# Rebalancing the prologue: weight-splitting work moved between GPSIMD and VectorE, with reordered VectorE, GPSIMD and TensorE start-up sequences

A Trainium2 kernel in raw Bass, reviewed for correctness before it was run.

## The reference

~~~python
import numpy as np
import jax
import jax.numpy as jnp
def _softmax(x, axis=-1):
    return jax.nn.softmax(x, axis=axis)
def _gelu(x):
    return jax.nn.gelu(x, approximate=True)
def _silu(x):
    return jax.nn.silu(x)
def _sigmoid(x):
    return jax.nn.sigmoid(x)
def _layernorm(x, axis=-1, eps=1e-05):
    m = jnp.mean(x, axis=axis, keepdims=True)
    v = jnp.var(x, axis=axis, keepdims=True)
    return (x - m) / jnp.sqrt(v + eps)
def _scatter_add(tgt, idx, src, axis=0):
    return tgt.at[idx].add(src)
def _segment_sum(src, seg, n):
    return jax.ops.segment_sum(src, seg, n)
kernel_name = 'mk_prb_d1_jaxref_r8_d83dfd'
def setup_inputs(seed: int=0):
    np.random.seed(seed)
    _w = jnp.asarray
    def _L0_attn_setup():
        import jax, jax.numpy as jnp
        import numpy as np
        H = 32
        G = 8
        D = 128
        HID = 512
        THETA = 10000.0
        def _rope(x, pos):
            half = D // 2
            inv_freq = 1.0 / THETA ** (jnp.arange(0, half, dtype=jnp.float32) / half)
            ang = pos[:, None].astype(jnp.float32) * inv_freq[None, :]
            cos = jnp.cos(ang)[None, None]
            sin = jnp.sin(ang)[None, None]
            x1, x2 = (x[..., :half], x[..., half:])
            return jnp.concatenate([x1 * cos - x2 * sin, x1 * sin + x2 * cos], axis=-1)
        key = jax.random.key(seed)
        ks = jax.random.split(key, 9)
        s = 0.02
        return {'hidden_states': jax.random.normal(ks[0], (1, 256, HID), jnp.float32), 'Wq': jax.random.normal(ks[1], (HID, H * D), jnp.float32) * s, 'bq': jnp.zeros((H * D,), jnp.float32), 'Wk': jax.random.normal(ks[2], (HID, G * D), jnp.float32) * s, 'bk': jnp.zeros((G * D,), jnp.float32), 'Wv': jax.random.normal(ks[3], (HID, G * D), jnp.float32) * s, 'bv': jnp.zeros((G * D,), jnp.float32), 'Wo': jax.random.normal(ks[4], (H * D, HID), jnp.float32) * s, 'bo': jnp.zeros((HID,), jnp.float32)}
    _L0_attn_in = _L0_attn_setup()
    def _L0_ffn_setup():
        import jax, jax.numpy as jnp
        import numpy as np
        ALPHA = 32
        R = 16
        SCALING = ALPHA / R
        key = jax.random.key(seed)
        k1, k2, k3, k4 = jax.random.split(key, 4)
        B_, S, D = (4, 256, 512)
        H, r, O = (8, R, 512)
        x = jax.random.normal(k1, (B_, S, D), dtype=jnp.float32)
        A = jax.random.normal(k2, (H, r, D), dtype=jnp.float32) * 0.02
        Bm = jax.random.normal(k3, (H, O, r), dtype=jnp.float32) * 0.02
        Wr = jax.random.normal(k4, (H, D), dtype=jnp.float32) * 0.02
        br = jnp.zeros((H,), dtype=jnp.float32)
        return {'x': x, 'A': A, 'B': Bm, 'Wr': Wr, 'br': br}
    _L0_ffn_in = _L0_ffn_setup()
    _d = {'L0_attn_hidden_states': _L0_attn_in['hidden_states'], 'L0_attn_Wq': _L0_attn_in['Wq'], 'L0_attn_bq': _L0_attn_in['bq'], 'L0_attn_Wk': _L0_attn_in['Wk'], 'L0_attn_bk': _L0_attn_in['bk'], 'L0_attn_Wv': _L0_attn_in['Wv'], 'L0_attn_bv': _L0_attn_in['bv'], 'L0_attn_Wo': _L0_attn_in['Wo'], 'L0_attn_bo': _L0_attn_in['bo'], 'L0_ffn_A': _L0_ffn_in['A'], 'L0_ffn_B': _L0_ffn_in['B'], 'L0_ffn_Wr': _L0_ffn_in['Wr'], 'L0_ffn_br': _L0_ffn_in['br']}
    _x0 = _d['L0_attn_hidden_states']
    _d['L0_attn_hidden_states'] = jax.random.normal(jax.random.fold_in(jax.random.key(seed), 1), (1, 1024, 512), dtype=_x0.dtype)
    del _x0
    return _d
def reference(L0_attn_hidden_states, L0_attn_Wq, L0_attn_bq, L0_attn_Wk, L0_attn_bk, L0_attn_Wv, L0_attn_bv, L0_attn_Wo, L0_attn_bo, L0_ffn_A, L0_ffn_B, L0_ffn_Wr, L0_ffn_br):
    def _L0_attn_ref(hidden_states, Wq, bq, Wk, bk, Wv, bv, Wo, bo):
        import jax, jax.numpy as jnp
        import numpy as np
        H = 32
        G = 8
        D = 128
        HID = 512
        THETA = 10000.0
        def _rope(x, pos):
            half = D // 2
            inv_freq = 1.0 / THETA ** (jnp.arange(0, half, dtype=jnp.float32) / half)
            ang = pos[:, None].astype(jnp.float32) * inv_freq[None, :]
            cos = jnp.cos(ang)[None, None]
            sin = jnp.sin(ang)[None, None]
            x1, x2 = (x[..., :half], x[..., half:])
            return jnp.concatenate([x1 * cos - x2 * sin, x1 * sin + x2 * cos], axis=-1)
        B, S, _ = hidden_states.shape
        R = H // G
        q = hidden_states @ Wq + bq
        k = hidden_states @ Wk + bk
        v = hidden_states @ Wv + bv
        q = q.reshape(B, S, H, D).transpose(0, 2, 1, 3)
        k = k.reshape(B, S, G, D).transpose(0, 2, 1, 3)
        v = v.reshape(B, S, G, D).transpose(0, 2, 1, 3)
        pos = jnp.arange(S)
        q = _rope(q, pos)
        k = _rope(k, pos)
        qg = q.reshape(B, G, R, S, D)
        scores = jnp.einsum('bgrsd,bgtd->bgrst', qg, k) / jnp.sqrt(jnp.float32(D))
        causal = jnp.tril(jnp.ones((S, S), dtype=bool))
        scores = jnp.where(causal[None, None, None], scores, jnp.finfo(scores.dtype).min)
        probs = jax.nn.softmax(scores, axis=-1)
        ctx = jnp.einsum('bgrst,bgtd->bgrsd', probs, v)
        ctx = ctx.reshape(B, H, S, D).transpose(0, 2, 1, 3).reshape(B, S, H * D)
        return ctx @ Wo + bo
    def _L0_ffn_ref(x, A, B, Wr, br):
        import jax, jax.numpy as jnp
        import numpy as np
        ALPHA = 32
        R = 16
        SCALING = ALPHA / R
        H = A.shape[0]
        router_logits = jnp.einsum('bsd,hd->bsh', x, Wr) + br
        scores = H * jax.nn.softmax(router_logits, axis=-1)
        low = jnp.einsum('bsd,hrd->bshr', x, A)
        out = jnp.einsum('bshr,hor,bsh->bso', low, B, scores)
        return SCALING * out
    x = L0_attn_hidden_states
    xn = _layernorm(x, axis=-1)
    x = x + _L0_attn_ref(xn, L0_attn_Wq, L0_attn_bq, L0_attn_Wk, L0_attn_bk, L0_attn_Wv, L0_attn_bv, L0_attn_Wo, L0_attn_bo) + _L0_ffn_ref(xn, L0_ffn_A, L0_ffn_B, L0_ffn_Wr, L0_ffn_br)
    return x
_drawn_inputs = setup_inputs
def setup_inputs(seed=0):
    import zlib
    import numpy as np
    out = dict(_drawn_inputs(seed))
    spreads = {'L0_attn_bq': (0.0, 0.8),
     'L0_attn_bk': (0.0, 0.8),
     'L0_attn_bv': (0.0, 0.1),
     'L0_attn_bo': (0.0, 0.1),
     'L0_ffn_br': (0.0, 0.1)}
    factors = {'L0_attn_Wq': 6.127, 'L0_attn_Wk': 5.973}
    for name, (base, spread) in spreads.items():
        noise = np.random.default_rng([zlib.crc32(name.encode()), seed]).standard_normal(out[name].shape)
        drawn = base * np.exp(spread * noise) if base else spread * noise
        out[name] = jnp.asarray(drawn.astype(out[name].dtype))
    for name, factor in factors.items():
        out[name] = (out[name] * factor).astype(out[name].dtype)
    return out
~~~

## The kernel before

This version passed the check below.

Parts that the change does not touch are left out, as marked.

~~~python
from contextlib import ExitStack
import numpy as np
import concourse.bass as bass
from concourse import mybir
F32 = mybir.dt.float32
F32R = mybir.dt.float32r
ALU = mybir.AluOpType
ACT = mybir.ActivationFunctionType
AX = mybir.AxisListType
P = 128
S, HID = 1024, 512
H, G, D = 32, 8, 128
R = H // G
E, RANK = 8, 16
ER = E * RANK
KT = HID // P
NT = S // P
HALF = S // 2
BLOCKS = NT * (NT + 1) // 2
EPS = 1e-5
ROOT_SCALE = float(D) ** -0.25
FFN_SCALE = 2.0 * E
MASKED = -1e30
UNITS = 2 + R
K_UNIT, V_UNIT, Q_UNIT = 0, 1, 2
PAIR = 2
PASSES = G // PAIR
STEPS = PAIR * NT
PT_SLOTS = 3
X_TILES = 2
PRE_TURNS = NT + 1
V_TURN = 6
V_TURN_STEPS = (1, 5)
CTX_EARLY = 6
SWAP_FROM = 0
C_TAKE = 1
ROWS_BLOCK = 2
ACT_NORM = 4
SPLIT_UNITS = {2: (0, 1), 3: (2, 3), 4: (4, 5)}
SPLIT_WO = {4: 0, 5: 1, 6: 2, 7: 3}
def gap_job(ls, gap, final=False):
    gl, i = divmod(ls, NT)
    k, part = {(0, "A"): (0, 0), (0, "B"): (0, 1), (0, "C"): (1, 0),
# ... lines 44 to 46 left out
    return None if final and job[0] >= PAIR else (job, part)
def ended_job(ls, gap, final=False):
    found = gap_job(ls, gap, final)
    return found[0] if found and found[1] == 1 else None
# ... lines 51 to 66 left out
def staged_local(c, unit):
    return unit in (K_UNIT, Q_UNIT + 1)
def staged_index(it, gl, c, unit):
    half = [sum(staged_local(j, u) for u in range(UNITS)) for j in range(2)]
# ... lines 71 to 118 left out
def build(nc, x, wq, wk, wv, wo, biases, bo, cos_t, sin_t, aw, b_t, br, out):
    x_v = x.rearrange("a (n p) d -> p (a n) d", p=P)
    out_v = out.rearrange("a (n p) d -> p (a n) d", p=P)
    w_v = {K_UNIT: wk.rearrange("(k p) n -> p k n", p=P),
           V_UNIT: wv.rearrange("(k p) n -> p k n", p=P),
           Q_UNIT: wq.rearrange("(k p) n -> p k n", p=P)}
    aw_v = aw.rearrange("(k p) n -> p k n", p=P)
    with ExitStack() as ctx:
        def sb(name, shape, dt=F32):
            return ctx.enter_context(nc.sbuf_tensor(name, shape, dt))
        def ps(name, shape):
            return ctx.enter_context(nc.psum_tensor(name, shape, F32))
        def sem(name):
            return ctx.enter_context(nc.semaphore(name))
# ... lines 133 to 209 left out
        lowT_done = sem("lowT_done")
        turn_lo = sem("turn_lo")
        masked = sem("masked")
        max_done = sem("max_done")
# ... lines 214 to 238 left out
        def split_dst(gl, c, unit):
            if unit == K_UNIT:
                return kT_hi[:, half_slot(gl, c), :], kT_lo[:, half_slot(gl, c), :]
            h = unit - Q_UNIT
            return qT_hi[:, h, c * HALF:(c + 1) * HALF], qT_lo[:, h, c * HALF:(c + 1) * HALF]
        @block.sync
        def _(sp):
            def load_unit(g, u):
                view = w_v[min(u, Q_UNIT)]
                col = g * (R * D) + (u - Q_UNIT) * D if u >= Q_UNIT else g * D
                sp.dma_start(w_stage[:, u % 2], view[:, :, bass.ds(col, D)]).then_inc(w_loaded[u % 2], 16)
            def load_wo(g, h):
# ... lines 251 to 282 left out
            with sp.Fori(0, PASSES - 1) as it:
                one_pass(it, False)
            one_pass(PASSES - 1, True)
            for i in range(NT):
# ... lines 287 to 289 left out
        @block.gpsimd
        def _(pool):
            def split_unit(it, gl, u):
                n = it * (UNITS * PAIR) + UNITS * gl + u
                pool.wait_ge(w_hi_done, n + 1)
                pool.tensor_tensor(w_lo[:, u], w_stage[:, u % 2], w_hi[:, u].bitcast(F32),
                                   ALU.subtract).then_inc(w_split, 1)
            def split_wo(it, gl, h):
                n = it * (R * PAIR) + R * gl + h
                pool.wait_ge(wo_hi_done, n + 1)
                pool.tensor_tensor(wo_lo[:, gl % 2, h, :], wo_stage[:, h % 2, :],
                                   wo_hi[:, gl % 2, h, :].bitcast(F32), ALU.subtract).then_inc(wo_split, 1)
            def rope(it, gl, c, unit, cos=False, sin=True):
                n = rope_index(it, gl, c, unit)
                b = rope_index(0, gl, c, unit) % 2
                hi, lo = split_dst(gl, c, unit)
                if sin:
                    pool.wait_ge(swapped, (n + 1) * 2)
                if cos:
                    pool.wait_ge(cos_done, n)
                    pool.tensor_tensor(straight[:, b], straight[:, b], cos_sb[:, c * HALF:(c + 1) * HALF],
                                       ALU.mult).then_inc(cos_done, 1)
                if sin:
                    pool.tensor_tensor(rot[:, b], rot[:, b], sin_sb[:, c * HALF:(c + 1) * HALF],
                                       ALU.mult).then_inc(sin_done, 1)
                pool.wait_ge(sin_done, n + 1)
                pool.wait_ge(cos_done, n + 1)
                pool.tensor_tensor(hi, straight[:, b], rot[:, b], ALU.add).then_inc(rope_hi, 1)
                pool.wait_ge(rope_hi, n + 1)
                pool.tensor_tensor(straight[:, b], straight[:, b], rot[:, b], ALU.add).then_inc(rope_summed, 1)
                pool.wait_ge(rope_summed, n + 1)
                pool.tensor_tensor(lo, straight[:, b], hi.bitcast(F32), ALU.subtract).then_inc(roped, 1)
            def set_biases(g, slot):
                pool.tensor_copy(bias_now[:, slot:slot + 1, :], bias_all[:, bass.ds(g, 1), :]).then_inc(biases_set, 1)
            pool.memset(ident[:], 0.0).then_inc(const_step, 1)
            pool.memset(mask[:], 0.0).then_inc(const_step, 1)
            pool.wait_ge(const_step, 2)
            pool.affine_select(out=ident[:], in_=ident[:], compare_op=ALU.not_equal, fill=1.0, base=0,
                               pattern=[[-1, P]], channel_multiplier=1).then_inc(consts_done, 1)
            pool.affine_select(out=mask[:], in_=mask[:], compare_op=ALU.is_ge, fill=MASKED, base=0,
                               pattern=[[-1, P]], channel_multiplier=1).then_inc(consts_done, 1)
            pool.wait_ge(bias_loaded, 16)
            set_biases(0, 0)
            pool.wait_ge(bo_loaded, 16)
            def add_bo(n):
                pool.wait_ge(xn_done, n + 1)
                pool.tensor_tensor(acc[:, n, :], acc[:, n, :], bo_sb, ALU.add).then_inc(bo_added, 1)
            add_bo(0)
            split_unit(0, 0, 2)
            add_bo(1)
            split_unit(0, 0, 3)
            pool.wait_ge(cos_loaded, 16)
            pool.wait_ge(sin_loaded, 16)
            rope(0, 0, 0, K_UNIT, sin=False)
            split_unit(0, 0, 4)
            rope(0, 0, 0, Q_UNIT, sin=False)
            split_unit(0, 0, 5)
            rope(0, 0, 0, Q_UNIT + 1, sin=False)
            add_bo(2)
            add_bo(3)
            rope(0, 0, 0, Q_UNIT + 2, sin=False)
            add_bo(4)
            rope(0, 0, 0, Q_UNIT + 3, sin=False)
            for n in range(5, NT):
                add_bo(n)
            rope(0, *ended_job(0, "B"), cos=True)
            def one_pass(it, final):
                for ls in range(STEPS):
                    gl, i = divmod(ls, NT)
                    in_final = final and gl == PAIR - 1
                    job = ended_job(ls, "C", final)
                    if job and job[2] != V_UNIT:
                        rope(it, *job)
                    if not in_final:
                        for u in SPLIT_UNITS.get(i, ()):
                            split_unit(it, gl + 1, u)
                        if i == 1:
                            set_biases(it * PAIR + gl + 1, (gl + 1) % 2)
                        if i in SPLIT_WO:
                            split_wo(it, gl + 1, SPLIT_WO[i])
                    if final and ls == STEPS - 1:
                        break
                    for gap in "AB":
                        job = ended_job(ls + 1, gap, final)
                        if job and job[2] != V_UNIT:
                            rope(it, *job, cos=(gap == "B"))
            with pool.Fori(0, PASSES - 1) as it:
                one_pass(it, False)
            one_pass(PASSES - 1, True)
        @block.scalar
        def _(act):
            def take_job(it, gl, c, unit, parts=(0, 1)):
                if 0 in parts:
                    act.wait_ge(projected, job_index(it, gl, c, unit) + 1)
                bias = bias_now[:, gl % 2, unit:unit + 1]
                src = job_ps(it, gl, c, unit)
                if unit == V_UNIT:
                    act.activation(vT[:, :], src[:, :], ACT.Identity, bias=bias).then_inc(v_taken, 1)
                    return
                n = rope_index(it, gl, c, unit)
                b = rope_index(0, gl, c, unit) % 2
                if 0 in parts and not (isinstance(n, int) and n < 2):
                    act.wait_ge(roped, n - 1)
                if staged(it, gl, c, unit):
                    act.activation(straight[:, b, :], src[:, :], ACT.Identity, bias=bias).then_inc(straight_set, 1)
                    return
                m = D // 2
                for part in parts:
                    to, frm = (slice(0, m), slice(m, D)) if part == 0 else (slice(m, D), slice(0, m))
                    act.activation(rot[to, b, :], src[frm, :], ACT.Identity, bias=bias[frm]).then_inc(swapped, 1)
            def swap_staged(it, gl, c, unit, part):
                if part == 0:
                    act.wait_ge(straight_set, staged_index(it, gl, c, unit) + 1)
                b = rope_index(0, gl, c, unit) % 2
                m = D // 2
                to, frm = (slice(0, m), slice(m, D)) if part == 0 else (slice(m, D), slice(0, m))
# ... lines 406 to 413 left out
            def v_turn_hi(it, u, slot):
                act.wait_ge(turned, it * (PAIR * (BLOCKS + 2)) + PRE_TURNS + u + 1)
                act.activation(v_hi[:, slot].rearrange("p b d -> p (b d)"), turn_ps[(PRE_TURNS + u) % 2][:, :],
                               ACT.Copy).then_inc(turn_hi, 1)
            def normalise(it, ls, h):
# ... lines 419 to 453 left out
            take_x(5)
            take_job(0, 0, 0, Q_UNIT)
            act.wait_ge(turned, V_TURN + 1)
            act.activation(v_hi[:, 0].rearrange("p b d -> p (b d)"), turn_ps[V_TURN % 2][:, :],
                           ACT.Copy).then_inc(turn_hi, 1)
            take_x(6)
            take_job(0, 0, 0, Q_UNIT + 1)
            take_x(7)
            take_job(0, 0, 0, Q_UNIT + 2)
            act.wait_ge(gate_step, 3)
            act.activation(logits[:], logits[:], ACT.Exp).then_inc(gate_exp, 1)
            take_job(0, 0, 0, Q_UNIT + 3)
            for b in range(2):
                act.wait_ge(low_turned, b + 1)
# ... lines 468 to 474 left out
            def one_pass(it, final):
                for ls in range(STEPS):
# ... lines 477 to 480 left out
                    for t in range(i + 1):
                        u, p = turn_local(ls, t, final), block_local(ls, t)
                        act.wait_ge(turned, it * (PAIR * (BLOCKS + 2)) + PRE_TURNS + u + 1)
                        act.wait_ge(block_summed, it * (PAIR * BLOCKS) + p + 1)
                        act.activation(pT_hi[:, p % PT_SLOTS, :], turn_ps[(PRE_TURNS + u) % 2][:, :],
                                       ACT.Copy).then_inc(turn_hi, 1)
                        for part in range(2 if late_swap else 0):
# ... lines 488 to 522 left out
            with act.Fori(0, PASSES - 1) as it:
                one_pass(it, False)
            one_pass(PASSES - 1, True)
        @block.vector
        def _(dve):
# ... lines 528 to 564 left out
            def score_part(it, ls, final):
# ... lines 566 to 587 left out
                normalise(it, ls, 3)
            def unit_hi(it, gl, u):
                dve.wait_ge(w_loaded[u % 2], (it * (UNITS * PAIR // 2) + UNITS // 2 * gl + u // 2 + 1) * 16)
                dve.tensor_copy(w_hi[:, u], w_stage[:, u % 2]).then_inc(w_hi_done, 1)
# ... lines 592 to 597 left out
                for n in tiles:
                    dve.bn_stats(stats[:, n, :], acc[:, n, :]).then_inc(stats_done, 1)
                for n in tiles:
                    dve.wait_ge(stats_done, n + 1)
                    dve.bn_aggr(mean_var[:, n, :], stats[:, n, :]).then_inc(mean_done, 1)
                dve.wait_ge(mean_done, tiles.stop)
                cols = slice(tiles.start, tiles.stop)
                dve.tensor_scalar(std[:, cols], mean_var[:, cols, 1], EPS, None, ALU.add).then_inc(var_done, 1)
            def invert_std(c):
                cols = slice(c * X_TILES, (c + 1) * X_TILES)
                dve.wait_ge(std_done, c + 1)
                dve.reciprocal(rstd[:, cols], std[:, cols]).then_inc(rstd_done, 1)
                dve.wait_ge(rstd_done, c + 1)
            def normal_x(n):
                if n >= 2:
                    dve.wait_ge(turned, x_turn(n - 2) + 1)
                dve.tensor_scalar(xn[:, n % 2], acc[:, n, :], mean_var[:, n, 0:1], rstd[:, n:n + 1],
                                  ALU.subtract, ALU.mult).then_inc(xn_done, 1)
            def x_lo(n):
                u = x_turn(n)
                dve.wait_ge(turn_hi, u + 1)
                lo_part(xT_lo[:, :, n * P:(n + 1) * P],
                        turn_ps[u % 2][:, :].rearrange("p (k t) -> p k t", k=KT),
                        xT_hi[:, :, n * P:(n + 1) * P]).then_inc(turn_lo, 1)
            def take_low(n):
                dve.wait_ge(gated_in, n + 1)
                dve.tensor_copy(logits[:, n, :], score_ps[n % 2][:, ER:ER + E]).then_inc(low_read, 1)
                dve.tensor_copy(low[:, n, :], score_ps[n % 2][:, 0:ER]).then_inc(low_read, 1)
            def first_unit(u):
                unit_hi(0, 0, u)
                dve.wait_ge(w_hi_done, u + 1)
                dve.tensor_tensor(w_lo[:, u], w_stage[:, u % 2], w_hi[:, u].bitcast(F32),
                                  ALU.subtract).then_inc(w_split, 1)
            def first_rows(h):
                rows_hi(0, 0, h)
                dve.wait_ge(wo_hi_done, h + 1)
                dve.tensor_tensor(wo_lo[:, 0, h, :], wo_stage[:, h % 2, :], wo_hi[:, 0, h, :].bitcast(F32),
                                  ALU.subtract).then_inc(wo_split, 1)
            def first_rope(unit):
                times_cos(0, 0, 0, unit)
                b = rope_index(0, 0, 0, unit) % 2
                dve.tensor_tensor(rot[:, b], rot[:, b], sin_sb[:, 0:HALF], ALU.mult).then_inc(sin_done, 1)
            stats_of(0)
            invert_std(0)
            normal_x(0)
            normal_x(1)
            stats_of(1)
            first_unit(0)
            invert_std(1)
            normal_x(2)
            x_lo(0)
            normal_x(3)
            x_lo(1)
            take_low(0)
            stats_of(2)
            first_unit(1)
            x_lo(2)
            take_low(1)
            invert_std(2)
            x_lo(3)
            normal_x(4)
            normal_x(5)
            unit_hi(0, 0, 2)
            dve.wait_ge(cos_loaded, 16)
            dve.wait_ge(sin_loaded, 16)
            dve.wait_ge(biases_set, 1)
            first_rope(K_UNIT)
            take_low(2)
            stats_of(3)
            x_lo(4)
            unit_hi(0, 0, 3)
            invert_std(3)
            normal_x(6)
            take_low(3)
            x_lo(5)
            first_rope(Q_UNIT)
            dve.wait_ge(turn_hi, V_TURN + 1)
            lo_part(v_lo[:, 0].rearrange("p b d -> p (b d)"), turn_ps[V_TURN % 2][:, :],
                    v_hi[:, 0].rearrange("p b d -> p (b d)")).then_inc(turn_lo, 1)
            unit_hi(0, 0, 4)
            normal_x(7)
            take_low(4)
            x_lo(6)
            first_rope(Q_UNIT + 1)
            unit_hi(0, 0, 5)
            take_low(5)
            x_lo(7)
            first_rows(0)
            take_low(6)
            take_low(7)
            dve.wait_ge(low_read, 2 * NT)
            dve.wait_ge(br_loaded, 16)
            dve.tensor_tensor(logits[:], logits[:], br_sb[:, None, :].to_broadcast([P, NT, E]), ALU.add)\
                .then_inc(gate_step, 1)
            dve.wait_ge(gate_step, 1)
            dve.tensor_reduce(gate_neg[:], logits[:], AX.X, ALU.max).then_inc(gate_step, 1)
            dve.wait_ge(gate_step, 2)
            dve.tensor_tensor(logits[:], logits[:], gate_neg[:, :, None].to_broadcast([P, NT, E]), ALU.subtract)\
                .then_inc(gate_step, 1)
            dve.wait_ge(gate_exp, 1)
            dve.tensor_reduce(gate_sum[:], logits[:], AX.X, ALU.add).then_inc(gate_step, 1)
            dve.wait_ge(gate_step, 4)
            dve.reciprocal(gate_inv[:], gate_sum[:]).then_inc(gate_step, 1)
            dve.wait_ge(gate_step, 5)
            dve.tensor_scalar(gate_inv[:], gate_inv[:], FFN_SCALE, None, ALU.mult).then_inc(gate_step, 1)
            dve.wait_ge(gate_step, 6)
            dve.tensor_tensor(logits[:], logits[:], gate_inv[:, :, None].to_broadcast([P, NT, E]), ALU.mult)\
                .then_inc(gate_step, 1)
            dve.wait_ge(gate_step, 7)
            low_e = low.rearrange("p n (e r) -> p (n e) r", e=E)
            dve.tensor_tensor(low_e, low_e,
                              logits[:].rearrange("p n e -> p (n e)")[:, :, None].to_broadcast([P, NT * E, RANK]),
                              ALU.mult).then_inc(gate_step, 1)
            def add_ffn(n):
                dve.wait_ge(ffn_out, n + 1)
                dve.wait_ge(bo_added, n + 1)
                dve.tensor_tensor(acc[:, n, :], ffn_ps[n % 3], acc[:, n, :], ALU.add).then_inc(acc_added, 1)
            first_rope(Q_UNIT + 2)
            first_rope(Q_UNIT + 3)
            dve.wait_ge(consts_done, 2)
            row_max(0, 0, 0)
            row_max(0, 0, 1)
            normalise(0, 0, 0)
            normalise(0, 0, 1)
            for n in range(3):
                add_ffn(n)
            row_max(0, 0, 2)
            add_ffn(3)
            add_ffn(4)
            row_max(0, 0, 3)
            normalise(0, 0, 2)
            add_ffn(5)
            normalise(0, 0, 3)
            add_ffn(6)
            add_ffn(7)
            first_rows(1)
            first_rows(2)
            first_rows(3)
            def v_turn_lo(it, u, slot):
                dve.wait_ge(turn_hi, it * (PAIR * (BLOCKS + 2)) + PRE_TURNS + u + 1)
                lo_part(v_lo[:, slot].rearrange("p b d -> p (b d)"), turn_ps[(PRE_TURNS + u) % 2][:, :],
                        v_hi[:, slot].rearrange("p b d -> p (b d)")).then_inc(turn_lo, 1)
            def add_output(it, ls):
                i = ls % NT
                dve.wait_ge(out_projected, it * STEPS + ls + 1)
                dve.tensor_tensor(acc[:, i, :], ctx_ps[:, :], acc[:, i, :], ALU.add).then_inc(acc_added, 1)
            def staged_cos(it, gl, c, unit):
                n = rope_index(it, gl, c, unit)
                b = rope_index(0, gl, c, unit) % 2
                dve.wait_ge(swapped, (n + 1) * 2)
                dve.wait_ge(cos_done, n)
                dve.tensor_tensor(straight[:, b], straight[:, b], cos_sb[:, c * HALF:(c + 1) * HALF],
                                  ALU.mult).then_inc(cos_done, 1)
            def next_weights(it, ls, t):
                gl, i = divmod(ls, NT)
                for n, u in enumerate(SPLIT_UNITS.get(i, ())):
                    if t == (1, i)[n]:
                        dve.wait_ge(projected, job_index(it, gl, 1, u) + 1)
                        unit_hi(it, gl + 1, u)
                if i in SPLIT_WO and t == ROWS_BLOCK:
                    dve.wait_ge(out_projected, it * STEPS + ls)
                    rows_hi(it, gl + 1, SPLIT_WO[i])
            def one_pass(it, final):
                for ls in range(STEPS):
                    gl, i = divmod(ls, NT)
                    in_final = final and gl == PAIR - 1
                    job = ended_job(ls, "C", final)
                    cos_job = staged_job(it, ls, final) if ended_job(ls, "A", final) else None
                    for t in range(i + 1):
                        u, p = turn_local(ls, t, final), block_local(ls, t)
                        dve.wait_ge(turn_hi, it * (PAIR * (BLOCKS + 2)) + PRE_TURNS + u + 1)
                        lo_part(pT_lo[:, p % PT_SLOTS, :], turn_ps[(PRE_TURNS + u) % 2][:, :],
                                pT_hi[:, p % PT_SLOTS, :]).then_inc(turn_lo, 1)
                        if not in_final:
                            next_weights(it, ls, t)
                        if cos_job and t == 2:
                            staged_cos(it, *cos_job)
                        if job and t == min(i, C_TAKE + 2) and job[2] != V_UNIT:
                            times_cos(it, *job)
                    v = v_turn(ls, final)
                    if v:
                        v_turn_lo(it, v[0], v[1])
                    if final and ls == STEPS - 1:
                        dve.wait_ge(ctx_hi_done, it * STEPS + ls + 1)
                        lo_part(ctx_lo[:], ctx_ps[:, :], ctx_hi[:]).then_inc(ctx_lo_done, 1)
                    else:
                        score_part(it, ls + 1, final)
                    add_output(it, ls)
            with dve.Fori(0, PASSES - 1) as it:
                one_pass(it, False)
            one_pass(PASSES - 1, True)
        @block.tensor
        def _(pe):
            def output(gl, heads):
                for h in heads:
                    w_h, w_l = wo_hi[:, gl % 2, h, :], wo_lo[:, gl % 2, h, :]
                    c_h, c_l = ctx_hi[:, h * P:(h + 1) * P], ctx_lo[:, h * P:(h + 1) * P]
                    pe.matmul(ctx_ps[:, :], c_h, w_h, start=(h == 0), stop=False)
                    pe.matmul(ctx_ps[:, :], c_h, w_l, start=False, stop=False)
                    last = pe.matmul(ctx_ps[:, :], c_l, w_h, start=False, stop=(h == R - 1))
                return last
            def project(it, job, part):
# ... lines 800 to 818 left out
                for k in (range(KT // 2) if part == 0 else range(KT // 2, KT)):
                    pe.matmul(o[:, :], w_hi[:, unit, k, :], xT_hi[:, k, cols], start=(k == 0), stop=False)
                    pe.matmul(o[:, :], w_hi[:, unit, k, :], xT_lo[:, k, cols], start=False, stop=False)
                    last = pe.matmul(o[:, :], w_lo[:, unit, k, :], xT_hi[:, k, cols],
                                     start=False, stop=(k == KT - 1))
                if part == 1:
                    last.then_inc(projected, 1)
            def fill(it, ls, gap, final=False):
                found = gap_job(ls, gap, final)
                if found:
                    project(it, *found)
            def score(it, ls, h):
# ... lines 831 to 834 left out
                if i % (NT // 2) == 0:
                    pe.wait_ge(roped, rope_index(it, gl, i // (NT // 2), Q_UNIT + h) + 1)
                q_hi, q_lo = qT_hi[:, h, i * P:(i + 1) * P], qT_lo[:, h, i * P:(i + 1) * P]
                base = score_base(i)
                for first, last_block in score_parts(i):
                    m = (last_block - first) * P
                    o = score_ps[h % 2][:, base + first * P:base + first * P + m]
                    k_hi, k_lo = (key_blocks(t, gl, first, last_block) for t in (kT_hi, kT_lo))
                    pe.matmul(o, q_hi, k_hi, start=True, stop=False)
                    pe.matmul(o, q_hi, k_lo, start=False, stop=False)
                    last = pe.matmul(o, q_lo, k_hi, start=False, stop=True)
                last.then_inc(scored, 1)
            def turn_v(u):
                for b in range(HALF // P):
                    last = pe.transpose(turn_ps[u % 2][:, b * P:(b + 1) * P], vT[:, b * P:(b + 1) * P], ident[:])
                last.then_inc(turned, 1)
            pe.wait_ge(consts_done, 1)
            pe.wait_ge(aw_loaded, 16)
            def gate_in(n):
                pe.wait_ge(xT_f_done, n + 1)
                if n >= 2:
                    pe.wait_ge(low_read, 2 * (n - 1))
                for k in range(KT):
                    last = pe.matmul(score_ps[n % 2][:, 0:ER + E], xT_f[:, n % 2, k, :], aw_sb[:, k, :],
                                     start=(k == 0), stop=(k == KT - 1))
                last.then_inc(gated_in, 1)
            def turn_x(n):
                u = x_turn(n)
                pe.wait_ge(xn_done, n + 1)
                if u >= 2:
                    pe.wait_ge(turn_lo, u - 1)
                for k in range(KT):
                    last = pe.transpose(turn_ps[u % 2][:, k * P:(k + 1) * P], xn[:, n % 2, k * P:(k + 1) * P],
                                        ident[:])
                    if n == 0 and k < PT_SLOTS:
                        last.then_inc(block_summed, 1)
                last.then_inc(turned, 1)
            def first_job(unit):
                project(0, (0, 0, unit), 0)
                project(0, (0, 0, unit), 1)
            turn_x(0)
            turn_x(1)
            gate_in(0)
            turn_x(2)
            gate_in(1)
            turn_x(3)
            pe.wait_ge(turn_lo, 4)
            first_job(K_UNIT)
            gate_in(2)
            turn_x(4)
            first_job(V_UNIT)
            gate_in(3)
            turn_x(5)
            first_job(Q_UNIT)
            pe.wait_ge(v_taken, 1)
            pe.wait_ge(turn_lo, V_TURN - 1)
            turn_v(V_TURN)
            gate_in(4)
            turn_x(6)
            first_job(Q_UNIT + 1)
            gate_in(5)
            turn_x(7)
            gate_in(6)
            first_job(Q_UNIT + 2)
            gate_in(7)
            first_job(Q_UNIT + 3)
            pe.wait_ge(low_read, 2 * NT)
            score(0, 0, 0)
            score(0, 0, 1)
            pe.wait_ge(gate_step, 8)
            for n in range(NT):
                last = pe.transpose(score_ps[n // 4][:, HID + n % 4 * P:HID + (n % 4 + 1) * P], low[:, n, :], ident[:])
                if n % 4 == 3:
                    last.then_inc(low_turned, 1)
            pe.wait_ge(turn_lo, PRE_TURNS)
            fill(0, 0, "A")
            def ffn(n):
                if n == 0:
                    pe.wait_ge(bt_loaded, 16)
                    pe.wait_ge(lowT_done, 1)
                if n == 1:
                    pe.wait_ge(lowT_done, 2)
                if n == 2:
                    pe.wait_ge(cos_done, UNITS - 1)
                if n >= 3:
                    pe.wait_ge(acc_added, n - 2)
                pe.matmul(ffn_ps[n % 3], lowT[:, n, :], bt_sb, start=True, stop=True).then_inc(ffn_out, 1)
            for n in range(4):
                ffn(n)
            score(0, 0, 2)
            ffn(4)
            score(0, 0, 3)
            for n in range(5, NT):
                ffn(n)
            fill(0, 0, "B")
            def one_pass(it, final):
                for ls in range(STEPS):
                    gl, i = divmod(ls, NT)
                    in_final = final and gl == PAIR - 1
                    turns = it * (PAIR * (BLOCKS + 2)) + PRE_TURNS
                    def turn(t, heads=range(R)):
                        u = turn_local(ls, t, final)
                        if heads[0] == 0:
                            pe.wait_ge(turn_lo, turns + u - 1)
                        if t == 2 and has_rest(ls):
                            pe.wait_ge(rest_done, rest_index(it, ls) + 1)
                        for h in heads:
                            last = pe.transpose(turn_ps[(PRE_TURNS + u) % 2][:, h * P:(h + 1) * P],
                                                probs[:, h, t * P:(t + 1) * P], ident[:])
                        if heads[-1] == R - 1:
                            last.then_inc(turned, 1)
                    pe.wait_ge(probs_done, early_index(it, ls + 1))
                    early = [h for h in range(R) if h not in late_heads(ls)]
                    for t in range(min(i + 1, 2)):
                        turn(t, early)
                    pe.wait_ge(late_probs_done, late_index(it, ls + 1))
                    for t in range(min(i + 1, 2)):
                        turn(t, late_heads(ls))
                    fill(it, ls, "C", final)
                    last_step = final and ls == STEPS - 1
                    v = v_turn(ls, final)
                    for t in range(i + 1):
                        if t == i and v:
                            pe.wait_ge(v_taken, v_index(it, *v[2]) + 1)
                            pe.wait_ge(turn_lo, turns + v[0] - 1)
                            turn_v(PRE_TURNS + v[0])
                        if t == i and not last_step:
                            score(it, ls + 1, 0)
                        if t + 2 <= i:
                            turn(t + 2)
                        u, p = turn_local(ls, t, final), block_local(ls, t)
                        if t == 0:
                            pe.wait_ge(acc_added, it * STEPS + NT + ls)
                        pe.wait_ge(turn_lo, turns + u + 1)
                        slot, b = half_slot(gl, t // (NT // 2)), t % (NT // 2)
                        pe.matmul(ctx_ps[:, :], v_hi[:, slot, b, :], pT_hi[:, p % PT_SLOTS, :],
                                  start=(t == 0), stop=False)
                        pe.matmul(ctx_ps[:, :], v_lo[:, slot, b, :], pT_hi[:, p % PT_SLOTS, :],
                                  start=False, stop=False)
                        last = pe.matmul(ctx_ps[:, :], v_hi[:, slot, b, :], pT_lo[:, p % PT_SLOTS, :],
                                         start=False, stop=(t == i))
                        last.then_inc(block_summed, 1)
                    if not last_step:
                        score(it, ls + 1, 1)
                        fill(it, ls + 1, "A", final)
                        score(it, ls + 1, 2)
                    pe.wait_ge(ctx_lo_done, it * STEPS + ls + 1)
# ... lines 982 to 984 left out
                    if not last_step:
                        score(it, ls + 1, 3)
                        if i % 2 == 1:
                            fill(it, ls + 1, "B", final)
                    output(gl, (1, 2, 3)).then_inc(out_projected, 1)
                    if i % 2 == 0:
                        fill(it, ls + 1, "B", final)
            with pe.Fori(0, PASSES - 1) as it:
                one_pass(it, False)
            one_pass(PASSES - 1, True)
def rope_tables():
    half = D // 2
    inv = (1.0 / np.float32(10000.0) ** (np.arange(half, dtype=np.float32) / np.float32(half))).astype(np.float32)
    ang = (np.arange(S, dtype=np.float32)[None, :] * inv[:, None]).astype(np.float32).astype(np.float64)
    cos, sin = ((ROOT_SCALE * f(ang)).astype(np.float32) for f in (np.cos, np.sin))
    return np.concatenate([cos, cos]), np.concatenate([-sin, sin])
def kernel(**inputs):
    import numpy as _np
    import concourse.bacc as _bacc
    from concourse import mybir as _mybir
    from concourse.bass_utils import run_bass_kernel_spmd as _run
    nc = _bacc.Bacc("TRN2", target_bir_lowering=False, num_devices=1, dynamic_dma_scratch_size=1024)
    a = {k[3:]: _np.asarray(v) for k, v in inputs.items()}
    cos_t, sin_t = rope_tables()
# ... lines 1009 to 1019 left out
    args = [nc.dram_tensor(k, v.shape, _mybir.dt.from_np(v.dtype), kind="ExternalInput").ap()
            for k, v in arrays.items()]
    out = nc.dram_tensor("out", (1, S, HID), _mybir.dt.float32, kind="ExternalOutput").ap()
# ... lines 1023 to 1026 left out
~~~

## The change

The change shortens the start-up phase before the main passes. The low-part splits of weight units 4 and 5 leave the slower GPSIMD queue and run on VectorE through `first_unit`. Transposed-x low parts, the first output-weight rows and the fourth rope are pulled earlier, so TensorE gets its operands sooner. TensorE runs its first gap projection before it waits for the router gate, filling time that was idle.

~~~diff
--- before.py
+++ after.py
@@ -340,16 +340,14 @@
             split_unit(0, 0, 3)
             pool.wait_ge(cos_loaded, 16)
             pool.wait_ge(sin_loaded, 16)
             rope(0, 0, 0, K_UNIT, sin=False)
-            split_unit(0, 0, 4)
-            rope(0, 0, 0, Q_UNIT, sin=False)
-            split_unit(0, 0, 5)
-            rope(0, 0, 0, Q_UNIT + 1, sin=False)
             add_bo(2)
             add_bo(3)
+            rope(0, 0, 0, Q_UNIT, sin=False)
+            add_bo(4)
+            rope(0, 0, 0, Q_UNIT + 1, sin=False)
             rope(0, 0, 0, Q_UNIT + 2, sin=False)
-            add_bo(4)
             rope(0, 0, 0, Q_UNIT + 3, sin=False)
             for n in range(5, NT):
                 add_bo(n)
             rope(0, *ended_job(0, "B"), cos=True)
@@ -648,14 +646,14 @@
             x_lo(0)
             normal_x(3)
             x_lo(1)
             take_low(0)
+            x_lo(2)
+            take_low(1)
+            x_lo(3)
             stats_of(2)
             first_unit(1)
-            x_lo(2)
-            take_low(1)
             invert_std(2)
-            x_lo(3)
             normal_x(4)
             normal_x(5)
             unit_hi(0, 0, 2)
             dve.wait_ge(cos_loaded, 16)
@@ -669,23 +667,24 @@
             invert_std(3)
             normal_x(6)
             take_low(3)
             x_lo(5)
+            first_unit(4)
+            first_rows(0)
             first_rope(Q_UNIT)
             dve.wait_ge(turn_hi, V_TURN + 1)
             lo_part(v_lo[:, 0].rearrange("p b d -> p (b d)"), turn_ps[V_TURN % 2][:, :],
                     v_hi[:, 0].rearrange("p b d -> p (b d)")).then_inc(turn_lo, 1)
-            unit_hi(0, 0, 4)
             normal_x(7)
             take_low(4)
             x_lo(6)
             first_rope(Q_UNIT + 1)
-            unit_hi(0, 0, 5)
+            first_unit(5)
             take_low(5)
             x_lo(7)
-            first_rows(0)
             take_low(6)
             take_low(7)
+            first_rope(Q_UNIT + 2)
             dve.wait_ge(low_read, 2 * NT)
             dve.wait_ge(br_loaded, 16)
             dve.tensor_tensor(logits[:], logits[:], br_sb[:, None, :].to_broadcast([P, NT, E]), ALU.add)\
                 .then_inc(gate_step, 1)
@@ -711,9 +710,8 @@
             def add_ffn(n):
                 dve.wait_ge(ffn_out, n + 1)
                 dve.wait_ge(bo_added, n + 1)
                 dve.tensor_tensor(acc[:, n, :], ffn_ps[n % 3], acc[:, n, :], ALU.add).then_inc(acc_added, 1)
-            first_rope(Q_UNIT + 2)
             first_rope(Q_UNIT + 3)
             dve.wait_ge(consts_done, 2)
             row_max(0, 0, 0)
             row_max(0, 0, 1)
@@ -723,15 +721,15 @@
                 add_ffn(n)
             row_max(0, 0, 2)
             add_ffn(3)
             add_ffn(4)
+            first_rows(1)
             row_max(0, 0, 3)
             normalise(0, 0, 2)
             add_ffn(5)
             normalise(0, 0, 3)
             add_ffn(6)
             add_ffn(7)
-            first_rows(1)
             first_rows(2)
             first_rows(3)
             def v_turn_lo(it, u, slot):
                 dve.wait_ge(turn_hi, it * (PAIR * (BLOCKS + 2)) + PRE_TURNS + u + 1)
@@ -900,15 +898,15 @@
             first_job(Q_UNIT + 3)
             pe.wait_ge(low_read, 2 * NT)
             score(0, 0, 0)
             score(0, 0, 1)
+            pe.wait_ge(turn_lo, PRE_TURNS)
+            fill(0, 0, "A")
             pe.wait_ge(gate_step, 8)
             for n in range(NT):
                 last = pe.transpose(score_ps[n // 4][:, HID + n % 4 * P:HID + (n % 4 + 1) * P], low[:, n, :], ident[:])
                 if n % 4 == 3:
                     last.then_inc(low_turned, 1)
-            pe.wait_ge(turn_lo, PRE_TURNS)
-            fill(0, 0, "A")
             def ffn(n):
                 if n == 0:
                     pe.wait_ge(bt_loaded, 16)
                     pe.wait_ge(lowT_done, 1)
~~~

## The check

The check is the build for the chip, then a run in the instruction-level simulator with its race detector on. The run must end, and the outputs must be finite and agree with the reference within bounds. The ways it can end:

A. it passes
B. a data race: two accesses to the same memory (SBUF, PSUM or DRAM) that nothing orders, a PSUM bank conflict among them
C. a semaphore race: a wait that different increments can meet, or an increment or clear that is not ordered with a wait and can change what the wait sees
D. deadlock or hang: instructions wait on each other for ever, whether the build finds the cycle, the simulator stops, or the run times out
E. NaN or inf turns up in an output or on the way
F. wrong values: finite, but they differ from the reference by more than the check allows
G. a read of memory that was never written or still holds another tile's data, or an access out of bounds
H. the build refuses the kernel: no space, an operand or instruction that the hardware rules do not allow, or a check of the builder such as low-precision accumulation
I. the chip stops the program with an error

## The review, before the run

**`w_split` (least trusted).** PE projections presumably wait on this count, and so does the SP reload of the two-slot `w_stage` ring; those wait lines are not shown.

Before the change, VectorE split units 0 and 1, and GPSIMD split units 2 to 5. The hand-over was ordered. `split_unit` waits `pool.wait_ge(w_hi_done, n + 1)`, and VectorE produces `w_hi_done` = 3 after its own `w_split` increment for unit 1. The increments therefore came in unit order.

Now the producers are VectorE (0, 1), GPSIMD (2, 3), VectorE (4, 5). The second hand-over needs GPSIMD's unit 3 increment to precede VectorE's unit 4 increment. `first_unit(4)` waits only on `w_loaded[0] >= 48` and on VectorE's own `w_hi_done >= 5`.

- The load of unit 4 reuses slot 0, so it needs unit 2 split (`w_split >= 3`). It does not need unit 3.
- VectorE's waits between `unit_hi(0, 0, 3)` and `first_unit(4)` are `std_done`, its own `rstd_done`, `turned`, `gated_in` and `turn_hi`. On PE these reach back to `turn_x(5)`, before `first_job(Q_UNIT)`. None passes through the split of unit 3.
- `first_rope(Q_UNIT + 1)` probably waits on GPSIMD's `roped`, which would order it behind split 3. It comes after `first_unit(4)`.

So `w_split = 4` can mean units {0,1,2,3} or {0,1,2,4}. In the second case PE could start `first_job(Q_UNIT + 1)` on an unwritten `w_lo[:, 3]`. SP could also load unit 5 over `w_stage[:, 1]` while GPSIMD still subtracts unit 3 from it. By duration GPSIMD probably finishes first, because VectorE has several operations in between, so the numbers could be right. Nothing enforces that order, though. Elsewhere the code orders shared counters explicitly, as in `dve.wait_ge(cos_done, n)` in `staged_cos`; `first_unit` has no such wait.

**VectorE order against ScalarE.** `x_lo(2)` and `x_lo(3)` now precede `stats_of(2)`. ScalarE, in lines not shown, turns `var_done` into `std_done` and also produces `turn_hi`. If its square root for chunk 2 sits before the take of tile 3, the two engines wait on each other. The old order placed `invert_std(2)` before `x_lo(3)`, so this is a real second suspicion that the shown code does not close.

**Output-weight rows.** All four `first_rows` stay on VectorE in order, so `wo_split` keeps its order. `first_rows(0)` now precedes `first_unit(5)`. This hangs only if SP issues that row load behind a wait for `w_split >= 6`, which is unlikely.

**Rope buffers.** `first_rope` calls keep the order K, Q, Q+1, Q+2, Q+3. GPSIMD consumes them in the same order, so `cos_done`, `sin_done` and `roped` still count consistently. Moving Q+2 ahead of the gate adds no cycle, because ScalarE takes Q+2 before its Exp.

**`add_bo` and `add_ffn`.** `add_bo` still runs 0 to 7, each after `xn_done`. `add_ffn(n)` still waits `bo_added >= n + 1`. Safe.

**PE reordering.** `fill(0, 0, "A")` keeps its `turn_lo >= PRE_TURNS` wait; nine turns are produced by `x_lo(7)`, ahead of the gate work. The gate chain on VectorE needs ScalarE's Exp and not the transposes that were moved, so no cycle appears. PSUM reuse by the job rests on waits in `project` that are not shown. The loop passes need those waits without any `gate_step`, so they should hold here too. The transposes write score columns from `HID` upward, in a bank apart from `take_low`'s columns.

**Shapes and numerics.** `first_unit(4)` and `first_unit(5)` perform the same copy and subtraction as before on the same slices. No value changes if the order holds.

The strongest finding is the shared `w_split` count with two unordered producers. A race detector should reject the wait for 4.

Chances: A 16%, B 8%, C 57%, D 15%, E 1%, F 1%, G 1%, H 1%, I 0%.

Forecast: C

## The result

The version failed with a semaphore race.

~~~text
SemaphoreRace: DVE (I-2666) increments semaphore 154:w_split from 4 to 5 and is not ordered after SP (I-67)'s wait for it >= 4, which can be met by Pool (I-302) (incremented it to 4) and also by this update: on hardware the wait may pass after either.
~~~

## The repair

A later version passed the same check. Against the failing version:

~~~diff
--- before.py
+++ after.py
@@ -331,30 +331,30 @@
             pool.wait_ge(bias_loaded, 16)
             set_biases(0, 0)
             pool.wait_ge(bo_loaded, 16)
             def add_bo(n):
                 pool.wait_ge(xn_done, n + 1)
                 pool.tensor_tensor(acc[:, n, :], acc[:, n, :], bo_sb, ALU.add).then_inc(bo_added, 1)
             add_bo(0)
             split_unit(0, 0, 2)
             add_bo(1)
-            split_unit(0, 0, 3)
             pool.wait_ge(cos_loaded, 16)
             pool.wait_ge(sin_loaded, 16)
             rope(0, 0, 0, K_UNIT, sin=False)
+            split_unit(0, 0, 3)
+            split_unit(0, 0, 4)
             add_bo(2)
-            add_bo(3)
+            split_unit(0, 0, 5)
             rope(0, 0, 0, Q_UNIT, sin=False)
-            add_bo(4)
             rope(0, 0, 0, Q_UNIT + 1, sin=False)
             rope(0, 0, 0, Q_UNIT + 2, sin=False)
             rope(0, 0, 0, Q_UNIT + 3, sin=False)
-            for n in range(5, NT):
+            for n in range(3, NT):
                 add_bo(n)
             rope(0, *ended_job(0, "B"), cos=True)
             def one_pass(it, final):
                 for ls in range(STEPS):
                     gl, i = divmod(ls, NT)
                     in_final = final and gl == PAIR - 1
                     job = ended_job(ls, "C", final)
                     if job and job[2] != V_UNIT:
                         rope(it, *job)
@@ -662,29 +662,29 @@
             first_rope(K_UNIT)
             take_low(2)
             stats_of(3)
             x_lo(4)
             unit_hi(0, 0, 3)
             invert_std(3)
             normal_x(6)
             take_low(3)
             x_lo(5)
-            first_unit(4)
+            unit_hi(0, 0, 4)
             first_rows(0)
             first_rope(Q_UNIT)
             dve.wait_ge(turn_hi, V_TURN + 1)
             lo_part(v_lo[:, 0].rearrange("p b d -> p (b d)"), turn_ps[V_TURN % 2][:, :],
                     v_hi[:, 0].rearrange("p b d -> p (b d)")).then_inc(turn_lo, 1)
+            unit_hi(0, 0, 5)
             normal_x(7)
             take_low(4)
             x_lo(6)
             first_rope(Q_UNIT + 1)
-            first_unit(5)
             take_low(5)
             x_lo(7)
             take_low(6)
             take_low(7)
             first_rope(Q_UNIT + 2)
             dve.wait_ge(low_read, 2 * NT)
             dve.wait_ge(br_loaded, 16)
             dve.tensor_tensor(logits[:], logits[:], br_sb[:, None, :].to_broadcast([P, NT, E]), ALU.add)\
                 .then_inc(gate_step, 1)
~~~

## Which parts matter

Each of these was run through the same check:

- only the part of the repair at lines 340 to 340 (from `split_unit(0, 0, 3)`) of the failing version: read memory that it had not written, or went out of bounds ("RuntimeError: Attempt to read data for sbuf tensor w_lo (id: 15) accessed memory that's uninitialized")
- only the part of the repair at lines 671 to 671 (from `first_unit(4)`) of the failing version: read memory that it had not written, or went out of bounds ("RuntimeError: Attempt to read data for sbuf tensor w_lo (id: 15) accessed memory that's uninitialized")
- the repair without its part at lines 340 to 340 (from `split_unit(0, 0, 3)`) of the failing version: failed with a data race ("RaceCondition: Single-core race (core 0) / READ(w_stage) without proper synchronization with prior op WRITE(w_stage) that updates w_loaded1 to 48, but this READ only waited on w_loaded1 >= 32. The prior op is SDMA packets on HWDGE queue of SP (qSPDynamicHW) engines 0,1,2,3,4,5,6,7,8,9,10,11,12,13,14,15 (#11 on engine 0). / Prior Instruction I-67 :  SP DMACopy wait:S[w_split]>=4 out=[dt.float32@w_stage_set+512:[[1024, 128], [128, 4], [1, 128]]] in=[dt.float32@wq_set+384:[[4096, 128], [524288, 4], [1, 128]]] queue=qSPDynamicHW mode=Copy oob_is_err=True cce")
- the repair without its part at lines 344 to 347 (from `add_bo(2)`) of the failing version: deadlocked ("DeadlockException: Deadlock detected! / simulate(): machine quiescent with 34 timeline(s) still parked — deadlock: /   core 0 I-2677: parked on SemWait { wait: SyncWait { sync_type: semaphore, id: 112, ant_name: Some("w_loaded1"), wait_mode: sem_ge_imm, wait_value: Some(48), wait_reg: None }, receive_overhead_ns: 7 }")
- the repair without its part at lines 351 to 351 (from `for n in range(5, NT):`) of the failing version: deadlocked ("DeadlockException: Deadlock detected! / simulate(): machine quiescent with 8 timeline(s) still parked — deadlock: /   core 0 I-1017: parked on SemWait { wait: SyncWait { sync_type: semaphore, id: 119, ant_name: Some("block_summed"), wait_mode: sem_ge_reg, wait_value: None, wait_reg: Some("Activation_tmp_1014") }, receive_overhead_ns: 8 }")
- the repair without its part at lines 671 to 671 (from `first_unit(4)`) of the failing version: failed with a data race ("RaceCondition: Single-core race (core 0) / WRITE(w_lo) without proper synchronization with prior op WRITE(w_lo) which is DVE instruction #55, but this WRITE is only synchronized with DVE instructions through #54. / Prior Instruction I-2670 : DVE TensorTensor wait:S[w_hi_done]>=5 out=[dt.float32r@w_lo_set+2048:[[3072, 128], [1, 512]]] in=[dt.float32@w_stage_set:[[1024, 128], [1, 512]], dt.float32@w_hi_set+2048:[[3072, 128], [1, 512]]] op=AluOpType.subtract  update:S[w_split]++1")

## Why

**The fault.** `w_split` counts finished units, and a wait for N is evidently meant to say that units 0 to N-1 are split. The change gives the count three stretches of producers. VectorE splits units 0 and 1, GPSIMD splits 2 and 3, and VectorE splits 4 and 5 through `first_unit(4)` and `first_unit(5)`. The second hand-over, from GPSIMD's unit 3 to VectorE's unit 4, is ordered by nothing.

**The waiter.** One of the part runs prints I-67 in full. It is the SP copy that waits `S[w_split]>=4`, reads `wq_set+384` and writes `w_stage_set+512`. Column 384 is 3 × 128, so `u - Q_UNIT` is 3 and the unit is 5. The destination is slot 1 of `w_stage`, which held unit 3. The wait for 4 is meant to say that unit 3 has been split.

**The arithmetic.** In the simulated run VectorE makes counts 1 and 2, and GPSIMD makes 3 and 4, the last by I-302. VectorE's third increment, from 4 to 5, is I-2666.

- It must be `first_unit(4)`. `first_unit(5)` waits for `w_loaded[1]` to reach (5 // 2 + 1) × 16 = 48, which I-67's own load supplies, so that increment is ordered behind I-67.
- `first_unit(4)` waits only on `w_loaded[0]` and on VectorE's own `w_hi_done`.
- If it ran before `split_unit(0, 0, 3)` finished, the count would reach 4 with units {0, 1, 2, 4}. SP would then load unit 5 over bytes that GPSIMD still reads.

Here GPSIMD happened to be first, and the checker objects that either increment can satisfy the wait.

**What removes it.** VectorE stops splitting units 4 and 5: line 671 becomes `unit_hi(0, 0, 4)`, and `first_unit(5)` gives way to an earlier `unit_hi(0, 0, 5)`. The part at 344 to 347 puts `split_unit(0, 0, 4)` and `split_unit(0, 0, 5)` on GPSIMD. Units 2 to 5 then come from one queue in order. The hand-over from VectorE is held by `pool.wait_ge(w_hi_done, n + 1)`, because unit 2's high part follows `first_unit(1)` on VectorE. This is a cure: a count again names a fixed set of units. It gives up moving units 4 and 5 to VectorE.

**What the part runs decide.**

- Line 671 alone: nobody splits unit 4, and `w_lo` is read unwritten.
- All but 671: VectorE and GPSIMD both write unit 4 of `w_lo`, a data race.
- All but 344 to 347: GPSIMD splits only unit 2, so the count stops at 3. In VectorE's order `unit_hi(0, 0, 5)` follows unit 4. It waits for `w_loaded1` at 48, which comes from SP's load, and that load waits for a fourth split. I-2677 is parked on exactly that value.
- Line 340 and its counterpart move the split of unit 3. Line 340 alone deletes the split, and the likely unwritten read is unit 3's, although the message names only `w_lo`. All but 340 splits unit 3 twice, and the second read races with I-67. Neither run shows that the new place matters. The version before the change passed with the old place.
- Line 351 is bookkeeping. Without it `add_bo(3)` and `add_bo(4)` disappear and `bo_added` ends at 6, while `add_ffn(6)` needs 7. The quoted `block_summed` wait belongs to one of eight parked timelines.

Moving `unit_hi(0, 0, 5)` earlier and dropping `first_unit(5)` were not run alone. The repair keeps the earlier `x_lo(2)` and `x_lo(3)`, the moved `fill(0, 0, "A")`, `first_rows` and `first_rope(Q_UNIT + 2)`, so none of these is the fault.

**Not settled.** The lines of `project` are left out. Whether TensorE's wait on `w_split` would also have been reported is not known. Keeping the splits on VectorE behind a `dve.wait_ge(w_split, 4)` was not run.

## On a chip

It could do harm: if VectorE's increment for unit 4 arrived before GPSIMD finished unit 3, SP could load unit 5 over `w_stage[:, 1]` mid-read and `w_lo[:, 3]` could be wrong, with no error from the semaphore. This rests on the code and on the Trainium skill, "Trainium Architecture — The Big Picture", which says engines run in parallel and synchronise only through semaphores. No chip run is shown, and in the simulated timing GPSIMD came first.

## The review in hindsight

The review named the cause and chose the right letter. The deciding step was to list the producers of `w_split` by unit, "VectorE (0, 1), GPSIMD (2, 3), VectorE (4, 5)", and then to ask what orders the second hand-over. It found that `first_unit(4)` "waits only on `w_loaded[0] >= 48` and on VectorE's own `w_hi_done >= 5`". From that it drew the two sets {0,1,2,3} and {0,1,2,4} for a count of 4. It also predicted the waiter that the tool named, SP's load of unit 5 over `w_stage[:, 1]`.

It followed VectorE's waits between `unit_hi(0, 0, 3)` and `first_unit(4)` instead of trusting durations, and said that the values could come out right while the order is still missing. That matches the run, where GPSIMD was in fact first.

Its second suspicion, a hang from `x_lo(2)` and `x_lo(3)` moving ahead of `stats_of(2)`, depended on lines that are left out. The repaired version keeps that order and passes, so it was no fault, and the review gave it a modest share.

## What to carry to other kernels

When work that increments a counting semaphore moves to another engine, write out the increments in order with the engine that makes each. At every change of engine where a wait on the count could be met by either engine's increment, find the wait that puts the earlier engine's last increment, or that wait on the count, before the later engine's first increment. Where a wait on the count stands for particular pieces, check that the awaited value cannot be reached while one of those pieces is unfinished. When a step is moved between queues, check that it is removed once and added once: in the part runs here, missing splits ended in unwritten reads or a deadlock, and doubled splits ended in data races.
